# A change to a kernel

A Trainium2 kernel in raw Bass. Each change is traced through the code before it is run; then its result is given, and at the end why.

## The inputs

The reference program's inputs, by name, type and shape:

~~~text
L0_attn_x: float32 [4, 1024, 128]
L0_attn_Wqkv: float32 [128, 384]
L0_attn_Wo: float32 [128, 128]
L0_attn_conv_w: float32 [128, 7]
L0_ffn_gate_W: float32 [128, 8]
L0_ffn_W1: float32 [8, 128, 64]
L0_ffn_b1: float32 [8, 64]
L0_ffn_W2: float32 [8, 64, 128]
L0_ffn_b2: float32 [8, 128]
L0_ffn_Ws1: float32 [128, 64]
L0_ffn_bs1: float32 [64]
L0_ffn_Ws2: float32 [64, 128]
L0_ffn_bs2: float32 [128]
L0_ffn_route_scale: float32 []
~~~

## The kernel

This version passes the check below. Parts that the changes do not touch are left out, as marked.

~~~python
from contextlib import ExitStack
import numpy as np
import concourse.bass as bass
from concourse import mybir
F32 = mybir.dt.float32
BF16 = mybir.dt.bfloat16
ALU = mybir.AluOpType
ACT = mybir.ActivationFunctionType
AX_X = mybir.AxisListType.X
P = 128
HEADS = 8
HD = P // HEADS
TAPS = 7
EXPERTS = 8
HID = 64
T = 1024
NT = T // P
HALF = 512
TPH = HALF // P
# ... lines 20 to 34 left out
TERM_BUFS = 4
WARM_UP = 28
FILL_SUM = 12
FILL_FRONT = 5
CH = 5
N_DMA = 16
N_SHIFT_DMA = 16 * 2 * len(SHIFTS)
N_PSA_FULL, N_PSA_FREE = 16, 14
PSA_V_TOK, PSA_FK_TOK, PSA_SCORES, PSA_SCORES_T, PSA_X, PSA_K, PSA_Q, PSA_V = range(8)
PSA_AHEAD = 2 * 4
# ... lines 45 to 56 stand in the diff
    return upto(b, N_PSA_FULL, PSA_AHEAD + 2 * use + half + 1)
def psF_bank(u, use):
    return upto(u, N_FRONT + N_HIDDEN, use) % 2
def freed(b, use, half):
    return upto(b, N_PSA_FREE, PSA_AHEAD + 2 * (use - (use > PSA_SCORES_T)) + half + 1)
class Chain:
    def __init__(self, sem, per_batch):
        self.sem, self.per_batch = sem, per_batch
    def start(self, eng, b):
        self.eng, self.b, self.n = eng, b, 0
    def __call__(self, ins):
        self.n += 1
        ins.then_inc(self.sem, 1)
        self.eng.wait_ge(self.sem, upto(self.b, self.per_batch, self.n))
    def done(self):
        assert self.n == self.per_batch, (self.n, self.per_batch)
def block_kernel(nc, x, Wqkv, Wo, conv_w, gate_W, W1, b1, W2, b2, Ws1, bs1, Ws2, bs2, route_scale, out):
    B = x.shape[0]
    x_tok = x.rearrange("b (j p) c -> b p j c", p=P)
    out_tok = out.rearrange("b (j p) c -> b p j c", p=P)
    with ExitStack() as ctx:
        def sb(name, shape, dt=F32):
            return ctx.enter_context(nc.sbuf_tensor(name, shape, dt))
        def psum(name, shape, dt=F32):
            return ctx.enter_context(nc.psum_tensor(name, shape, dt))
        def sem(name):
# ... lines 83 to 102 stand in the diff
        rscale = sb("rscale", [P, 1])
        row_mean = sb("row_mean", [P, 1 + CH])
        x_in = sb("x_in", [P, NT, P])
# ... lines 106 to 129 left out
        xnT = sb("xnT", [P, T])
        kT = sb("kT", [P, PRE + T])
        vT = sb("vT", [P, VPRE + T])
        qT = sb("qT", [P, T])
        kexp, fkT = sb("kexp", [P, T]), sb("fkT", [P, T])
        qexp, fqT = sb("qexp", [P, T]), sb("fqT", [P, T])
        ksum = sb("ksum", [P, 1])
        kv = sb("kv", [P, P])
        prods = sb("prods", [P, 2 * QUADS, T])
        convT = sb("convT", [P, T])
        tapT = sb("tapT", [P, T])
        space = prods[:].rearrange("p a t -> p (a t)")
        n_terms = TERM_BUFS * NV * P
        terms = space[:, 0:n_terms].rearrange("p (a m c) -> p a m c", a=TERM_BUFS, m=NV)
        low_terms = space[:, n_terms:n_terms + T].rearrange("p (j c) -> p j c", c=P)
        hT = space[:, n_terms + T:n_terms + 2 * T]
# ... lines 146 to 157 stand in the diff
        psG = psum("psG", [P, 2, HALF])
        psH = psum("psH", [P, HALF])
        psY = psum("psY", [P, HALF])
        psF = psum("psF", [P, 2, HALF])
        wqkv_ld, conv_ld, wo_ld, ffn_ld = sem("wqkv_ld"), sem("conv_ld"), sem("wo_ld"), sem("ffn_ld")
        x_in_ld, x_res_ld, out_stored = sem("x_in_ld"), sem("x_res_ld"), [sem(f"out_stored{h}") for h in range(2)]
        pool_set, zeros_set, consts_ready = sem("pool_set"), sem("zeros_set"), sem("consts_ready")
        ident_ready = sem("ident_ready")
        w_zeroed, w_means, w_centred = sem("w_zeroed"), sem("w_means"), sem("w_centred")
        stats1 = sem("stats1")
        bn_done = sem("bn_done")
        ln1_ready, ln2_ready, ln3_ready, ln4_ready = sem("ln1_ready"), sem("ln2_ready"), sem("ln3_ready"), sem("ln4_ready")
        ln1_step, ln2_step, ln3_step, ln4_step = sem("ln1_step"), sem("ln2_step"), sem("ln3_step"), sem("ln4_step")
        xn_ready, xn_kept = sem("xn_ready"), sem("xn_kept")
        psA_full, psA_free, scores_read = sem("psA_full"), sem("psA_free"), sem("scores_read")
        k_feat, q_feat = sem("k_feat"), sem("q_feat")
        fk_ready, fq_ready = sem("fk_ready"), sem("fq_ready")
        kv_summed, kv_ready = sem("kv_summed"), sem("kv_ready")
        prod_ready, group_summed = sem("prod_ready"), sem("group_summed")
        logit_ready, prob_ready, softmax_step = sem("logit_ready"), sem("prob_ready"), sem("softmax_step")
        v_shifted, low_ready, low_used = sem("v_shifted"), sem("low_ready"), sem("low_used")
        pool_prod_ready = sem("pool_prod_ready")
        terms_ready, terms_summed = sem("terms_ready"), sem("terms_summed")
        conv_step, hT_ready, y_ready, yc_ready = sem("conv_step"), sem("hT_ready"), sem("y_ready"), sem("yc_ready")
# ... lines 182 to 190 stand in the diff
        conv_chain = Chain(conv_step, N_CONV_STEPS)
        def bank(tile):
            return tile // TPH, bass.ts(tile % TPH, P)
        def product(eng, s, q):
            off = TERMS[SLOTS * q + s]
            t0 = HALF if off == 512 else 0
            return eng.tensor_tensor(prods[:, QUADS * (s % 2) + q, t0:T], qT[:, t0:T],
                                     kT[:, PRE - off + t0:PRE - off + T], ALU.mult)
        def x2_of(u):
            return x2[:] if u < 2 * B - 2 else qexp[:].rearrange("p (j c) -> p j c", c=P)
# ... lines 201 to 207 stand in the diff
            if u < 2 * B - 2:
                return psF[:, psF_bank(u, N_FRONT + c), :]
            return (psF[:, 0, :], psF[:, 1, :], psY[:], psA[:, 0, :])[LAST_BANKS[last_chunk(u, c)]]
        def outputs(u):
            if u < 2 * B - 3:
                return psG[:, 0, :] if u % 2 else psY[:]
            return psY[:] if u == 2 * B - 1 else psA[:, u % 2, :]
        def output_tile(u, n):
            return (psH if u == 2 * B - 1 and n >= TPH // 2 else outputs(u))[:, bass.ts(n, P)]
# ... lines 217 to 223 stand in the diff
            sp.dma_start(x_in[:], x_tok[0]).then_inc(x_in_ld, 16)
            sp.dma_start(wqkv[:], Wqkv).then_inc(wqkv_ld, 16)
            sp.dma_start(cw[:], conv_w).then_inc(conv_ld, 16)
            sp.dma_start(wo[:], Wo).then_inc(wo_ld, 16)
            sp.dma_start(x_res[:], x_tok[0]).then_inc(x_res_ld, 16)
# ... lines 229 to 240 stand in the diff
            sp.dma_start(rscale[:], route_scale.rearrange("(a n) -> a n", a=1).to_broadcast([P, 1])).then_inc(ffn_ld, 16)
            def load_next(b):
                sp.wait_ge(xn_ready, upto(b, NT, NT))
                sp.dma_start(x_in[:], x_tok[b + 1]).then_inc(x_in_ld, 16)
            def load_residual(b):
                sp.wait_ge(x2_ready, upto(b, NT, 0))
                sp.dma_start(x_res[:], x_tok[b]).then_inc(x_res_ld, 16)
            def shift_v(b):
                sp.wait_ge(psA_free, freed(b, PSA_V_TOK, 1))
                for n, off in enumerate(SHIFTS):
                    sp.dma_start(v_shift[off:P, n], v_tok[0:P - off]).then_inc(v_shifted, 16)
                    sp.dma_start(v_shift[0:off, n, 1:NT], v_tok[P - off:P, 0:NT - 1]).then_inc(v_shifted, 16)
            def store(u):
                for part in end_parts(u):
                    sp.wait_ge(out_ready[u % 2], upto(u // 2, TPH, part[-1] + 1))
                    tiles = slice(u % 2 * TPH + part[0], u % 2 * TPH + part[-1] + 1)
                    sp.dma_start(out_tok[u // 2][:, tiles], y_out[:, tiles]).then_inc(out_stored[u % 2], 16)
# ... lines 258 to 266 left out
                if b:
                    store(2 * b - 2)
# ... lines 269 to 275 stand in the diff
            nc.gpsimd.memset(ident[:], 0.0)
            nc.gpsimd.memset(head_sel[:], 1.0)
            nc.gpsimd.memset(head_mask[:], 1.0)
            nc.gpsimd.memset(slot_sel[:], 0.0)
            nc.gpsimd.memset(gate_sel[:], 0.0)
            nc.gpsimd.memset(mask[:], 0.0).then_inc(pool_set, 1)
            pool.wait_ge(pool_set, 1)
            nc.gpsimd.affine_select(out=ident[:], in_=ident[:], compare_op=ALU.not_equal, fill=1.0, base=0,
                                    pattern=[[-1, P]], channel_multiplier=1).then_inc(ident_ready, 1)
            def constants():
                nc.gpsimd.affine_select(out=head_sel[:], in_=head_sel[:], compare_op=ALU.is_ge, fill=0.0, base=0,
                                        pattern=[[-HD, HEADS]], channel_multiplier=1)
                v = head_mask[:].rearrange("p (h d) -> p h d", h=HEADS)
                nc.gpsimd.affine_select(out=v, in_=v, compare_op=ALU.is_ge, fill=0.0, base=0,
                                        pattern=[[-HD, HEADS], [0, HD]], channel_multiplier=1).then_inc(pool_set, 1)
                pool.wait_ge(pool_set, 2)
                nc.gpsimd.affine_select(out=head_sel[:], in_=head_sel[:], compare_op=ALU.is_ge, fill=0.0, base=HD - 1,
                                        pattern=[[HD, HEADS]], channel_multiplier=-1)
                nc.gpsimd.affine_select(out=v, in_=v, compare_op=ALU.is_ge, fill=0.0, base=HD - 1,
                                        pattern=[[HD, HEADS], [0, HD]], channel_multiplier=-1).then_inc(pool_set, 1)
                pool.wait_ge(pool_set, 3)
# ... lines 297 to 300 left out
            def more_constants():
                for m, off in enumerate(TERMS):
# ... lines 303 to 305 left out
                    else:
                        nc.gpsimd.affine_select(out=v, in_=v, compare_op=ALU.is_ge, fill=-BIG, base=-off,
                                                pattern=[[P, NT], [0, HEADS]], channel_multiplier=1)
                for n, off in enumerate(SHIFTS):
# ... lines 310 to 321 stand in the diff
                pool.wait_ge(step, value)
                return nc.gpsimd.tensor_tensor(rstd[:, cols], var[:, cols], neg_half[:, cols], ALU.pow)
            def ln1(b):
# ... lines 325 to 327 left out
                nc.gpsimd.tensor_scalar(neg_mean[:, b % 3, :], mv[:, :, 0], -1.0, 0.0, ALU.mult, ALU.add)
                rstd_of(var1, mv[:, :, 1], 1.0, rstd1, ln1_step, upto(b, 2, 1), slice(0, NT)).then_inc(ln1_step, 1)
                pool.wait_ge(ln1_step, upto(b, 2, 2))
                nc.gpsimd.tensor_tensor(nmr1[:], neg_mean[:, b % 3, :], rstd1[:], ALU.mult).then_inc(ln1_ready, 1)
# ... lines 332 to 341 left out
            def conv_start(b):
# ... lines 343 to 348 left out
                conv_chain(nc.gpsimd.tensor_scalar(convT[:], vT[:, VPRE:VPRE + T], cw[:, TAPS - 1:TAPS], 0.0,
                                                   ALU.mult, ALU.add))
# ... lines 351 to 360 left out
            def ln3(u):
# ... lines 362 to 365 left out
                nc.gpsimd.tensor_tensor(nmr3[:, cols], neg_mean[:, u // 2 % 3, cols], rstd3[:, cols],
                                        ALU.mult).then_inc(ln3_ready, 1)
# ... lines 368 to 383 left out
            for b in range(B + 1):
                attn, ffn, more = b < B, b >= 1, b < B - 1
# ... lines 386 to 415 left out
        def _(act):
            def copy(dst, src):
                return nc.scalar.activation(dst, src, ACT.Copy)
            def evacuate(b, use, half, dst):
                act.wait_ge(psA_full, filled(b, use, half))
                copy(dst, psA[:, half, :]).then_inc(psA_free, 1)
# ... lines 422 to 428 left out
            def keep_normed(b):
                act.wait_ge(yc_ready, upto(b, 2, 0))
                copy(xn_res[:], xn[:]).then_inc(xn_kept, 1)
# ... lines 432 to 444 left out
            def features(b):
                act.wait_ge(psA_free, freed(b - 1, PSA_Q, 1))
                nc.scalar.activation(kexp[:], kT[:, PRE:PRE + T], ACT.Exp)
                nc.scalar.activation(fkT[:], kT[:, PRE:PRE + T], ACT.Relu).then_inc(k_feat, 1)
# ... lines 449 to 458 left out
            def scores(b):
                for half in range(2):
                    evacuate(b, PSA_SCORES, half, scoresT[:, bass.ts(half, HALF)])
# ... lines 462 to 466 left out
            def half_cols(u):
                return bass.ts(u % 2, HALF)
# ... lines 469 to 473 left out
            def norm3_squares(u):
                for n, j in enumerate(unit_tiles(u)):
                    act.wait_ge(x2_ready, upto(u, TPH, n + 1))
                    last = nc.scalar.activation(squares[:, j, :], x2_of(u)[:, j, :], ACT.Square,
                                                bias=neg_mean[:, u // 2 % 3, j:j + 1], accum_out=ss3[:, j:j + 1])
                last.then_inc(ss3_ready, 1)
            def normalise3(u):
                act.wait_ge(ln3_ready, u + 1)
                for j in unit_tiles(u):
                    last = nc.scalar.activation(xn3[:, j, :], x2_of(u)[:, j, :], ACT.Identity, bias=nmr3[:, j:j + 1],
                                                scale=rstd3[:, j:j + 1])
                last.then_inc(xn3_ready, 1)
# ... lines 486 to 495 stand in the diff
                                     ACT.Exp, scale=-1.0).then_inc(front_free, 1)
            def hidden(u, chunks):
                if u == 0:
# ... lines 499 to 515 stand in the diff
                for i, part in enumerate(end_parts(u)):
                    act.wait_ge(experts_summed, u + 1 + i)
                    for n in part:
# ... lines 519 to 522 left out
            def scale_outputs(u):
# ... lines 524 to 526 left out
                for j in range(TPH):
                    last = nc.scalar.activation(y_out[:, j, :], outputs(u)[:, bass.ts(j, P)], ACT.Copy,
# ... lines 529 to 536 left out
            for b in range(B + 1):
                attn, ffn, more = b < B, b >= 1, b < B - 1
                u0, u1 = 2 * b - 2, 2 * b - 1
                if attn:
                    if b == 0:
                        token_major_v(b)
                    if b == 0:
                        token_major_fk(b)
# ... lines 545 to 551 stand in the diff
                        hidden(u0, range(0, 2))
                    if more and b:
                        normalise1(b + 1, range(0, TPH))
                    scores(b)
                    if more:
# ... lines 557 to 570 stand in the diff
                    if ffn:
                        hidden(u1, range(0, 2))
                    if ffn:
                        norm4(u0)
                    if more:
                        evacuate_q(b + 1)
# ... lines 577 to 585 stand in the diff
                    norm2(2 * b)
                    if not more:
# ... lines 588 to 591 left out
                    if more:
                        evacuate_v(b + 1)
                    if more:
# ... lines 595 to 599 left out
                        if ffn:
                            norm4(u1)
# ... lines 602 to 618 stand in the diff
                    norm4(u1)
        @block.vector
        def _(dve):
            nc.vector.memset(w1[:, 4 * P:5 * P], 0.0).then_inc(w_zeroed, 1)
            nc.vector.memset(w2[:, 4, :], 0.0).then_inc(w_zeroed, 1)
            nc.vector.memset(hid[0:32, 4, :], 1.0)
            nc.vector.memset(hid[32:HID, 4, :], 0.0)
            nc.vector.memset(ksum_sel[:], 0.0).then_inc(zeros_set, 1)
            def stats(b):
# ... lines 628 to 632 left out
                for j in range(NT):
                    last = nc.vector.bn_aggr(mv[:, j, :], bn[:, j, :])
# ... lines 635 to 641 stand in the diff
                nc.vector.tensor_reduce(row_mean[:, 1:1 + CH], w2[:], AX_X, ALU.add).then_inc(w_means, 1)
                dve.wait_ge(w_means, 1)
                nc.vector.tensor_scalar(row_mean[:], row_mean[:], 1.0 / P, None, ALU.mult).then_inc(w_means, 1)
                dve.wait_ge(w_means, 2)
                nc.vector.tensor_scalar(wo[:], wo[:], row_mean[:, 0:1], None, ALU.subtract)
                nc.vector.tensor_tensor(w2[:], w2[:], row_mean[:, 1:1 + CH].unsqueeze(2).to_broadcast([P, CH, P]),
                                        ALU.subtract).then_inc(w_centred, 1)
# ... lines 649 to 665 left out
            def linear_state(b, beside):
                dve.wait_ge(fk_ready, upto(b, 1, 1))
                nc.vector.tensor_scalar(ksum_sel[:, 16:16 + HEADS], head_sel[:], ksum[:], None, ALU.mult)
                beside(0)
                dve.wait_ge(kv_summed, upto(b, 1, 1))
                nc.vector.tensor_tensor(kv[:], psY[:, 0:P], head_mask[:], ALU.mult).then_inc(kv_ready, 1)
                beside(1)
            def softmax_logits(b):
# ... lines 674 to 687 left out
                nc.vector.tensor_tensor(logit[:], logit[:], top[:].unsqueeze(2).to_broadcast([P, NT, NM, HEADS]),
                                        ALU.subtract).then_inc(logit_ready, 1)
# ... lines 690 to 706 left out
            def weigh(b, j, beside):
# ... lines 708 to 712 left out
                def term(m0, m1, src):
                    w = wgt[:, j, m0:m1, :].unsqueeze(3).to_broadcast([P, m1 - m0, HEADS, HD])
                    dst = terms[:, j % TERM_BUFS, m0:m1, :].rearrange("p m (h d) -> p m h d", d=HD)
                    return nc.vector.tensor_tensor(dst, src.rearrange("p m (h d) -> p m h d", d=HD), w, ALU.mult)
# ... lines 717 to 726 left out
            def add_conv(b, half):
                dve.wait_ge(terms_summed, upto(b, NT, TPH * (half + 1)))
                dve.wait_ge(conv_step, upto(b, N_CONV_STEPS, N_CONV_STEPS))
                cols = bass.ts(half, HALF)
                nc.vector.tensor_tensor(hT[:, cols], psH[:], convT[:, cols], ALU.add).then_inc(hT_ready, 1)
            def add_normed(b, half):
                dve.wait_ge(y_ready, upto(b, 2, half + 1))
                dve.wait_ge(xn_kept, upto(b, 1, 1))
                tiles = slice(half * TPH, (half + 1) * TPH)
                nc.vector.tensor_tensor(yc[:, tiles, :], psY[:].rearrange("p (j c) -> p j c", c=P),
                                        xn_res[:, tiles, :], ALU.add).then_inc(yc_ready, 1)
            def residual(u, beside=lambda n: None):
# ... lines 739 to 743 left out
                for j in range(half * TPH, (half + 1) * TPH):
                    nc.vector.scalar_tensor_tensor(out=x2_of(u)[:, j, :], in0=yc[:, j, :], scalar=rstd2[:, j:j + 1],
                                                   in1=x_res[:, j, :], op0=ALU.mult, op1=ALU.add).then_inc(x2_ready, 1)
# ... lines 747 to 761 stand in the diff
                        ins = ts(den_, gexp[:], 1.0, None, ALU.add)
                    elif n == 1:
                        ins = rec(sig, den_)
                    elif n == 2:
                        ins = ts(score, sig, rscale[:], None, ALU.mult)
                    elif n == 3:
                        ins = red(m1, score, AX_X, ALU.max)
                    elif n == 4:
                        ins = tt(eq, score, spread(m1), ALU.is_equal)
                    elif n == 5:
                        ins = tt(cand, eq, first_pref[:], ALU.mult)
                    elif n == 6:
                        ins = red(c1, cand, AX_X, ALU.max)
                    elif n == 7:
                        ins = tt(one1, cand, spread(c1), ALU.is_equal)
                    elif n == 8:
                        ins = nc.vector.scalar_tensor_tensor(out=rest, in0=one1, scalar=-BIG, in1=score,
                                                             op0=ALU.mult, op1=ALU.add)
                    elif n == 9:
                        ins = red(m2, rest, AX_X, ALU.max)
                    elif n == 10:
                        ins = tt(eq, rest, spread(m2), ALU.is_equal)
                    elif n == 11:
                        ins = tt(cand, eq, first_pref[:], ALU.mult)
                    elif n == 12:
                        ins = red(c2, cand, AX_X, ALU.max)
                    elif n == 13:
                        ins = tt(one2, cand, spread(c2), ALU.is_equal)
                    elif n == 14:
                        ins = tt(both, one1, one2, ALU.add)
                    elif n == 15:
                        ins = tt(both, both, score, ALU.mult)
                    elif n == 16:
# ... lines 795 to 814 stand in the diff
                for c in chunks:
                    dve.wait_ge(gate_spread, upto(u, 4, c + 1))
                    if u >= 2 * B - 2:
                        dve.wait_ge(hidden_free, upto(u, N_HIDDEN, c + 1))
                    nc.vector.tensor_tensor(hid[:, c, cols], hid[:, c, cols], psG[:, c % 2, :],
                                            ALU.mult).then_inc(gated, 1)
            def finish(u):
                if u >= 2:
                    dve.wait_ge(out_stored[u % 2], upto(u // 2, N_DMA, 0))
                for i, part in enumerate(end_parts(u)):
                    dve.wait_ge(ln4_ready, u + 1 + i)
                    for n in part:
                        j = u % 2 * TPH + n
                        nc.vector.scalar_tensor_tensor(out=y_out[:, j, :], in0=output_tile(u, n), scalar=rstd4[:, j:j + 1],
                                                       in1=x2_of(u)[:, j, :], op0=ALU.mult,
# ... lines 830 to 833 left out
            for b in range(B + 1):
                attn, ffn, more = b < B, b >= 1, b < B - 1
                u0, u1 = 2 * b - 2, 2 * b - 1
                if attn:
# ... lines 838 to 841 left out
                    if more:
# ... lines 843 to 847 left out
                def gate_step_of(u, first):
                    def beside(n):
                        if attn and ffn:
                            gates(u, (first + n,))
                    return beside
                if attn and not more:
# ... lines 854 to 856 left out
                if ffn:
                    residual(u1)
                if more:
                    products(b, 2, gate_step_of(u0, 0))
                if attn:
                    linear_state(b, gate_step_of(u0, 2 if more else 0))
# ... lines 863 to 869 stand in the diff
                    softmax_weights(b)
                    weigh_low(b)
# ... lines 872 to 878 stand in the diff
                                gate_hidden(u1, range(j - 5, j - 3))
                        if j == TPH:
# ... lines 881 to 884 left out
                    add_conv(b, 1)
                    if more:
# ... lines 887 to 893 stand in the diff
                        gate_hidden(u0, (c,))
                        done = step
                    gates(u1, range(done, N_GATE_STEPS))
# ... lines 897 to 901 left out
        def _(pe):
            def claim_psA(b, use, half):
                if use == PSA_X:
                    if b >= 0:
                        pe.wait_ge(scores_read, upto(b, 2, half + 1))
                elif use == PSA_V_TOK:
                    pe.wait_ge(psA_free, freed(b - 1, PSA_V, half))
                else:
                    pe.wait_ge(psA_free, freed(b, use - 1, half))
            def turn(b, use, src, later_half=None):
                for j in range(NT):
# ... lines 913 to 915 left out
                    if j % TPH == 0:
                        claim_psA(b, use, h)
                    ins = pe.transpose(psA[:, h, cols], src(j), ident[:])
                    if j % TPH == TPH - 1:
                        ins.then_inc(psA_full, 1)
            def project(b, use, part):
                for half in range(2):
                    claim_psA(b, use, half)
                    pe.matmul(psA[:, half, :], wqkv[:, bass.ts(part, P)], xnT[:, bass.ts(half, HALF)],
# ... lines 925 to 939 left out
            def linear_state(b, first):
                if not first:
                    pe.wait_ge(yc_ready, upto(b, 2, 0))
                pe.wait_ge(psA_free, freed(b, PSA_FK_TOK, 1))
                for j in range(NT):
                    ins = pe.matmul(psY[:, 0:P], fk_tok[:, j, :], v_tok[:, j, :], start=(j == 0), stop=(j == NT - 1))
                ins.then_inc(kv_summed, 1)
# ... lines 947 to 972 left out
            def low(b):
# ... lines 974 to 976 left out
                for j in range(NT):
                    dst = (psY if j // TPH else psH)[:, bass.ts(j % TPH, P)]
                    ins = pe.matmul(dst, fqT[:, bass.ts(j, P)], kv[:], start=True, stop=True)
                ins.then_inc(low_ready, 1)
            def sum_terms(b, j):
# ... lines 982 to 986 left out
                dst = psH[:, bass.ts(j % TPH, P)]
                pe.matmul(dst, low_terms[:, j, :], ident[:], is_transpose=True, start=True, stop=False)
                live = [m for m in range(NV) if TERMS[m] < P or TERMS[m] // P <= j]
                for m in live:
                    ins = pe.matmul(dst, terms[:, j % TERM_BUFS, m, :], ident[:], is_transpose=True,
                                    start=False, stop=(m == live[-1]))
                ins.then_inc(terms_summed, 1)
            def output(b, half):
# ... lines 995 to 997 left out
                elif b:
                    pe.wait_ge(out_scaled, b)
                for j in range(TPH * half, TPH * (half + 1)):
                    ins = pe.matmul(psY[:, bass.ts(j % TPH, P)], hT[:, bass.ts(j, P)], wo[:], start=True, stop=True)
# ... lines 1002 to 1004 left out
            def half_cols(u):
                return bass.ts(u % 2, HALF)
            def turn_x3(u):
                if u == 2 * B - 2:
                    pe.wait_ge(hT_ready, 2 * B)
                elif u == 2 * B - 1:
                    pe.wait_ge(front_free, upto(u, N_FRONT, 0))
                elif u:
                    pe.wait_ge(hidden_free, upto(u, N_HIDDEN, -1))
                pe.wait_ge(xn3_ready, u + 1)
                for n, j in enumerate(unit_tiles(u)):
                    ins = pe.transpose(front(u, X3)[:, bass.ts(n, P)], xn3[:, j, :], ident[:])
                ins.then_inc(front_full, 1)
            def gate_logits(u):
                if u == 2 * B - 2:
                    pe.wait_ge(yc_ready, 2 * B)
# ... lines 1021 to 1032 stand in the diff
                    k = last_chunk(u, c)
                    if k in (2, 3):
                        pe.wait_ge(front_free, upto(u + 1, N_FRONT, 2))
                    elif k > 3:
                        before = max(i for i in range(k) if LAST_BANKS[i] == LAST_BANKS[k])
                        pe.wait_ge(hidden_free, upto(2 * B - 2, N_HIDDEN, before + 1))
# ... lines 1039 to 1045 stand in the diff
                if 0 < u < 2 * B - 1:
                    pe.wait_ge(gated, upto(u, 4, 0))
# ... lines 1048 to 1071 stand in the diff
                        if n == tiles[0] and c < CH - 1:
                            pe.wait_ge(gated, upto(u, 4, c + 1))
                        ins = pe.matmul(output_tile(u, n), hid[:, c, bass.ts(j, P)], w2[:, c, :],
                                        start=(c == CH - 1), stop=(c == CH - 2))
                    if n in [part[-1] for part in end_parts(u)]:
                        ins.then_inc(experts_summed, 1)
            def keep_busy(n, bank=psH):
                for k in range(n):
                    pe.transpose(bank[:, bass.ts(k % TPH, P)], ident[:], ident[:])
            pe.wait_ge(ident_ready, 1)
            keep_busy(WARM_UP, psG[:, 0, :])
# ... lines 1083 to 1087 left out
            for b in range(B + 1):
                attn, ffn, more = b < B, b >= 1, b < B - 1
                u0, u1 = 2 * b - 2, 2 * b - 1
                if attn:
                    if b == 0:
                        token_major_v(b)
                        token_major_fk(b)
                        pe.wait_ge(consts_ready, 1)
# ... lines 1096 to 1105 stand in the diff
                    keep_busy(FILL_SUM)
                    sum_heads(b, 2)
                    if ffn:
# ... lines 1109 to 1115 stand in the diff
                    if ffn:
                        turn_x3(u1)
                        gates_expert_major(u0)
                    if more:
                        turn_x(b + 1)
                    if ffn:
# ... lines 1122 to 1128 stand in the diff
                        hidden(u1, range(0, 2))
                    if b == 0:
                        project_q(b + 1)
                    if ffn:
                        experts_out(u0)
# ... lines 1134 to 1140 stand in the diff
                                spread_gates(u1, range(2 * (j - 5), 2 * (j - 4)))
                        if more:
                            if j == 1 and b:
# ... lines 1144 to 1150 left out
                    if more:
                        token_major_v(b + 1)
                        token_major_fk(b + 1)
                    if ffn:
                        experts_out(u1, range(TPH if more else TPH - 1))
                else:
# ... lines 1157 to 1179 stand in the diff
                    experts_out(u0, (1,))
                    spread_gates(u1, (2,))
                    experts_out(u0, (2,))
# ... lines 1183 to 1203 left out
~~~

## The check

Each version is built for the chip and then run in the instruction-level simulator with its race detector on. The run must end, and the outputs must be finite and agree with the reference within bounds. A version can fail by a data race, a semaphore race, a deadlock, NaN or inf, wrong values, a read of memory that it has not written, or a refusal by the build. The simulator fills memory that was never written with NaN and refuses most reads of bytes that still belong to an earlier tile.

## Change 1, to the kernel above

~~~diff
--- before.py
+++ after.py
@@ -45,12 +45,12 @@
 N_PRODUCTS = (4, 6, 8)
 N_SOFTMAX_STEPS = 5
 N_CONV_STEPS = 2 * TAPS - 1
-N_FRONT = 3
-N_HIDDEN = 4
-X3, C4, LOGITS = range(N_FRONT)
-N_GATE_STEPS = 24
-LAST_BANKS = (0, 1, 2, 3, 0, 1, 2, 0)
-LAST_GATE_STEPS = (12, 15, 18, 21)
+N_FRONT = 2
+N_HIDDEN = CH
+X3, LOGITS = range(N_FRONT)
+N_GATE_STEPS = 19
+LAST_BANKS = (0, 1, 2, 3, 0, 1, 2, 0, 1, 2)
+LAST_GATE_STEPS = (10, 13, 15, 17)
 def upto(b, per_batch, n):
     return b * per_batch + n
 def filled(b, use, half):
@@ -83,20 +83,20 @@
             return ctx.enter_context(nc.semaphore(name))
         ctx.enter_context(nc.allow_non_contiguous_dma(reason="small bias vectors"))
         ident = sb("ident", [P, P])
-        identb = sb("identb", [P, P], BF16)
         head_sel = sb("head_sel", [P, HEADS])
         head_mask = sb("head_mask", [P, P])
         slot_sel = sb("slot_sel", [P, SLOTS, 32])
         ksum_sel = sb("ksum_sel", [P, 32])
         mask = sb("mask", [P, NT, NM, HEADS])
         first_pref = sb("first_pref", [P, TPH, EXPERTS])
-        gate_sel = sb("gate_sel", [24, 4, P], BF16)
+        gate_sel = sb("gate_sel", [EXPERTS, 4, P])
         table_load = sb("table_load", [P, 1])
         neg_half = sb("neg_half", [P, NT])
         wqkv = sb("wqkv", [P, 3 * P])
         wo = sb("wo", [P, P])
         cw = sb("cw", [P, TAPS])
         w1 = sb("w1", [P, CH * P])
+        gw = sb("gw", [P, EXPERTS])
         w2 = sb("w2", [P, CH, P])
         b1c = sb("b1c", [P, 4])
         bs1c = sb("bs1c", [P, 1])
@@ -146,12 +146,10 @@
         scoresT = space[:, 7 * T:8 * T]
         assert n_terms + 2 * T <= 8 * T
         x3T = sb("x3T", [P, T])
-        gate_shared = sb("gate_shared", [P, T])
         gexp = sb("gexp", [P, TPH, EXPERTS])
-        gtmp = [sb(f"gtmp{i}", [P, TPH, EXPERTS]) for i in range(10)]
+        gtmp = [sb(f"gtmp{i}", [P, TPH, EXPERTS]) for i in range(9)]
         gmax = [sb(f"gmax{i}", [P, TPH]) for i in range(6)]
-        gparts = sb("gparts", [P, TPH, 3, EXPERTS], BF16)
-        gT = sb("gT", [24, 2, HALF], BF16)
+        gate_w = sb("gate_w", [P, 2, TPH, EXPERTS])
         hid = sb("hid", [P, CH, T])
         y_out = sb("y_out", [P, NT, P])
         psA = psum("psA", [P, 2, HALF])
@@ -182,9 +180,9 @@
         ss2_ready, x2_ready, ss3_ready, xn3_ready = sem("ss2_ready"), sem("x2_ready"), sem("ss3_ready"), sem("xn3_ready")
         front_full, front_free = sem("front_full"), sem("front_free")
         hidden_full, hidden_free = sem("hidden_full"), sem("hidden_free")
-        gates_turned, shared_ready = sem("gates_turned"), sem("shared_ready")
+        gates_turned, gate_rows_ready = sem("gates_turned"), sem("gate_rows_ready")
         gate_spread, gated = sem("gate_spread"), sem("gated")
-        gate_step, gT_ready, experts_summed = sem("gate_step"), sem("gT_ready"), sem("experts_summed")
+        gate_step, experts_summed = sem("gate_step"), sem("experts_summed")
         ss4_ready, out_scaled = sem("ss4_ready"), sem("out_scaled")
         out_ready = [sem(f"out_ready{h}") for h in range(2)]
         softmax_chain = Chain(softmax_step, N_SOFTMAX_STEPS)
@@ -201,7 +199,7 @@
         def front(u, use):
             if u < 2 * B - 2:
                 return psF[:, psF_bank(u, use), :]
-            return psY[:] if use == C4 else psH[:]
+            return psY[:] if use == LOGITS else psH[:]
         def last_chunk(u, c):
             return N_HIDDEN * (u - (2 * B - 2)) + c
         def hidden_bank(u, c):
@@ -217,7 +215,7 @@
         def end_parts(u):
             return [range(0, TPH // 2), range(TPH // 2, TPH)] if u == 2 * B - 1 else [range(TPH)]
         def turned_gates(u):
-            return (psG[0:24, 1, :] if u < 2 * B - 1 else psH[0:24, :]).bitcast(BF16)[:, 0:HALF]
+            return psG[0:EXPERTS, 1, :] if u < 2 * B - 1 else psH[0:EXPERTS, :]
         block = ctx.enter_context(nc.Block())
         @block.sync
         def _(sp):
@@ -229,12 +227,11 @@
             sp.wait_ge(w_zeroed, 2)
             sp.dma_start(w1[:, 0:EXPERTS * HID].rearrange("d (e h) -> d e h", e=EXPERTS),
                          W1.rearrange("e d h -> d e h")).then_inc(ffn_ld, 16)
-            sp.dma_start(w1[:, 4 * P:4 * P + EXPERTS], gate_W).then_inc(ffn_ld, 16)
+            sp.dma_start(gw[:], gate_W).then_inc(ffn_ld, 16)
             sp.dma_start(w1[:, 4 * P + HID:5 * P], Ws1).then_inc(ffn_ld, 16)
             sp.dma_start(w2[:, 0:4, :], W2.rearrange("(c e) h n -> (e h) c n", e=2)).then_inc(ffn_ld, 16)
-            for part in range(3):
-                sp.dma_start(w2[8 * part:8 * part + 8, 4, :], b2).then_inc(ffn_ld, 16)
-            sp.dma_start(w2[24:25, 4, :], bs2.rearrange("(a n) -> a n", a=1)).then_inc(ffn_ld, 16)
+            sp.dma_start(w2[0:EXPERTS, 4, :], b2).then_inc(ffn_ld, 16)
+            sp.dma_start(w2[EXPERTS:EXPERTS + 1, 4, :], bs2.rearrange("(a n) -> a n", a=1)).then_inc(ffn_ld, 16)
             sp.dma_start(w2[HID:P, 4, :], Ws2).then_inc(ffn_ld, 16)
             sp.dma_start(b1c[:], b1.rearrange("(c e) h -> (e h) c", e=2)).then_inc(ffn_ld, 16)
             sp.dma_start(bs1c[HID:P, :], bs1.rearrange("(h a) -> h a", a=1)).then_inc(ffn_ld, 16)
@@ -269,7 +266,7 @@
             store(2 * B - 1)
             for half in range(2):
                 sp.wait_ge(out_stored[half], upto(B, N_DMA, half * N_DMA))
-        N_FFN_LD = 16 * 12
+        N_FFN_LD = 16 * 10
         @block.gpsimd
         def _(pool):
             nc.gpsimd.memset(neg_half[:], -0.5)
@@ -310,12 +307,11 @@
                     nc.gpsimd.memset(v_shift[0:off, n, 0, :], 0.0)
                 for e in range(EXPERTS):
                     nc.gpsimd.memset(first_pref[:, :, e:e + 1], float(EXPERTS - e))
-                for part in range(3):
-                    v = gate_sel[:].rearrange("r c (a n) -> r c a n", a=2)
-                    nc.gpsimd.affine_select(out=v, in_=v, compare_op=ALU.not_equal, fill=1.0, base=-EXPERTS * part,
-                                            pattern=[[-2, 4], [-1, 2], [0, HID]],
-                                            channel_multiplier=1).then_inc(pool_set, 1)
-                    pool.wait_ge(pool_set, 4 + part)
+                v = gate_sel[:].rearrange("r c (a n) -> r c a n", a=2)
+                nc.gpsimd.affine_select(out=v, in_=v, compare_op=ALU.not_equal, fill=1.0, base=0,
+                                        pattern=[[-2, 4], [-1, 2], [0, HID]],
+                                        channel_multiplier=1).then_inc(pool_set, 1)
+                pool.wait_ge(pool_set, 4)
                 nc.gpsimd.memset(neg_half[0:1, 0:1], -0.5).then_inc(consts_ready, 1)
             def rstd_of(var, src, scale, rstd, step, value, cols):
                 nc.gpsimd.tensor_scalar(var[:, cols], src, scale, EPS, ALU.mult, ALU.add).then_inc(step, 1)
@@ -486,10 +482,8 @@
             def evacuate_x3(u):
                 act.wait_ge(front_full, upto(u, N_FRONT, 1))
                 copy(x3T[:, half_cols(u)], front(u, X3)).then_inc(front_free, 1)
-            def gate_logits(u):
+            def gate_exps(u):
                 act.wait_ge(front_full, upto(u, N_FRONT, 2))
-                copy(gate_shared[:, half_cols(u)], front(u, C4)).then_inc(front_free, 1)
-                act.wait_ge(front_full, upto(u, N_FRONT, 3))
                 if u:
                     act.wait_ge(gate_step, upto(u - 1, N_GATE_STEPS, 1))
                 nc.scalar.activation(gexp[:], front(u, LOGITS)[:, 0:TPH * EXPERTS].rearrange("p (j e) -> p j e", e=EXPERTS),
@@ -499,17 +493,12 @@
                     act.wait_ge(ffn_ld, N_FFN_LD)
                 for c in chunks:
                     act.wait_ge(hidden_full, upto(u, N_HIDDEN, c + 1))
-                    nc.scalar.activation(hid[:, c, half_cols(u)], hidden_bank(u, c), ACT.Gelu,
-                                         bias=b1c[:, c:c + 1]).then_inc(hidden_free, 1)
-            def shared_hidden(u):
-                nc.scalar.activation(hid[HID:P, 4, half_cols(u)], gate_shared[HID:P, half_cols(u)], ACT.Gelu,
-                                     bias=bs1c[HID:P, :]).then_inc(shared_ready, 1)
-            def gates_expert_major(u):
+                    rows, bias = (slice(HID, P), bs1c) if c == CH - 1 else (slice(0, P), b1c[:, c:c + 1])
+                    nc.scalar.activation(hid[rows, c, half_cols(u)], hidden_bank(u, c)[rows, :], ACT.Gelu,
+                                         bias=bias[rows, :]).then_inc(hidden_free, 1)
+            def gate_rows(u):
                 act.wait_ge(gates_turned, u + 1)
-                copy(gT[:, u % 2, :], turned_gates(u)).then_inc(gT_ready, 1)
-            def gate_rows(u):
-                act.wait_ge(gT_ready, u + 1)
-                copy(hid[0:24, 4, half_cols(u)], gT[:, u % 2, :]).then_inc(shared_ready, 1)
+                copy(hid[0:EXPERTS, 4, half_cols(u)], turned_gates(u)).then_inc(gate_rows_ready, 1)
             def norm4(u):
                 if u == 2 * B - 1:
                     act.wait_ge(ln4_step, u - 1)
@@ -545,7 +534,7 @@
                     if ffn:
                         evacuate_x3(u0)
                     if ffn:
-                        gate_logits(u0)
+                        gate_exps(u0)
                     keep_normed(b)
                     if ffn:
                         norm3_squares(u1)
@@ -557,14 +546,12 @@
                         normalise1(b + 1, range(TPH if b else 0, NT))
                     if ffn:
                         normalise3(u1)
-                        hidden(u0, range(2, 4))
-                        shared_hidden(u0)
-                        gates_expert_major(u0)
+                        hidden(u0, range(2, CH))
                         gate_rows(u0)
                         evacuate_x3(u1)
                     exponentials(b)
                     if ffn:
-                        gate_logits(u1)
+                        gate_exps(u1)
                     if more:
                         evacuate_x(b + 1)
                         evacuate_k(b + 1)
@@ -577,9 +564,7 @@
                     if ffn:
                         scale_outputs(u0)
                     if ffn:
-                        hidden(u1, range(2, 4))
-                        shared_hidden(u1)
-                        gates_expert_major(u1)
+                        hidden(u1, range(2, CH))
                         gate_rows(u1)
                     if more:
                         features(b + 1)
@@ -602,17 +587,14 @@
                 else:
                     evacuate_x3(u0)
                     norm3_squares(u1)
-                    gate_logits(u0)
+                    gate_exps(u0)
                     normalise3(u1)
                     evacuate_x3(u1)
-                    gate_logits(u1)
-                    shared_hidden(u0)
-                    gates_expert_major(u0)
-                    hidden(u0, range(0, 4))
+                    gate_exps(u1)
+                    hidden(u0, range(0, 3))
                     gate_rows(u0)
-                    hidden(u1, range(0, 4))
-                    gates_expert_major(u1)
-                    shared_hidden(u1)
+                    hidden(u0, range(3, CH))
+                    hidden(u1, range(0, CH))
                     gate_rows(u1)
                     norm4(u0 - 1)
                     norm4(u0)
@@ -635,7 +617,6 @@
                 last.then_inc(stats1, 1)
             def centre_weights():
                 dve.wait_ge(consts_ready, 1)
-                nc.vector.tensor_copy(identb[:], ident[:])
                 dve.wait_ge(wo_ld, 16)
                 nc.vector.tensor_reduce(row_mean[:, 0:1], wo[:], AX_X, ALU.add)
                 dve.wait_ge(ffn_ld, N_FFN_LD)
@@ -747,15 +728,15 @@
                     beside(j % TPH)
             def gates(u, steps):
                 bc = [P, TPH, EXPERTS]
-                den_, sig, score, eq, cand, one1, rest, one2, both, g = (t[:] for t in gtmp)
+                den_, sig, score, eq, cand, one1, rest, one2, both = (t[:] for t in gtmp)
                 m1, c1, m2, c2, msum, mrec = (t[:] for t in gmax)
                 tt, ts, red = nc.vector.tensor_tensor, nc.vector.tensor_scalar, nc.vector.tensor_reduce
-                rec, copy = nc.vector.reciprocal, nc.vector.tensor_copy
+                rec = nc.vector.reciprocal
                 def spread(t):
                     return t.unsqueeze(2).to_broadcast(bc)
                 for n in steps:
                     if n == 0:
-                        dve.wait_ge(front_free, upto(u, N_FRONT, 3))
+                        dve.wait_ge(front_free, upto(u, N_FRONT, 2))
                     if n or u:
                         dve.wait_ge(gate_step, upto(u, N_GATE_STEPS, n))
                     if n == 0:
@@ -795,20 +776,8 @@
                         ins = tt(msum, m1, m2, ALU.add)
                     elif n == 17:
                         ins = rec(mrec, msum)
-                    elif n == 18:
-                        ins = tt(g, both, spread(mrec), ALU.mult)
-                    elif n == 19:
-                        if u:
-                            dve.wait_ge(gates_turned, u)
-                        ins = copy(gparts[:, :, 0, :], g)
-                    elif n == 20:
-                        ins = tt(rest, g, gparts[:, :, 0, :], ALU.subtract)
-                    elif n == 21:
-                        ins = copy(gparts[:, :, 1, :], rest)
-                    elif n == 22:
-                        ins = tt(cand, rest, gparts[:, :, 1, :], ALU.subtract)
                     else:
-                        ins = copy(gparts[:, :, 2, :], cand)
+                        ins = tt(gate_w[:, u % 2], both, spread(mrec), ALU.mult)
                     ins.then_inc(gate_step, 1)
             def gate_hidden(u, chunks):
                 cols = bass.ts(u % 2, HALF)
@@ -863,7 +832,7 @@
                     if b == 0:
                         dve.wait_ge(consts_ready, 2)
                     if ffn:
-                        gates(u0, range(4 if more else 2, 24))
+                        gates(u0, range(4 if more else 2, N_GATE_STEPS))
                     softmax_logits(b)
                     if ffn:
                         gate_hidden(u0, range(0, 4))
@@ -872,7 +841,8 @@
                     for j in range(NT):
                         def two_gate_steps(n):
                             if ffn and j < TPH:
-                                gates(u1, range(2 * (3 * j + n), 2 * (3 * j + n + 1)))
+                                first = 2 * (3 * j + n)
+                                gates(u1, range(first, min(first + 2, N_GATE_STEPS)))
                         weigh(b, j, two_gate_steps)
                         if ffn:
                             if j in (5, 7):
@@ -887,7 +857,7 @@
                         key_features(b + 1)
                     add_normed(b, 1)
                 else:
-                    gates(u0, range(0, 24))
+                    gates(u0, range(0, N_GATE_STEPS))
                     done = 0
                     for c, step in enumerate(LAST_GATE_STEPS):
                         gates(u1, range(done, step))
@@ -1021,12 +991,9 @@
                 elif u < 2 * B - 2 and u:
                     pe.wait_ge(hidden_free, upto(u, N_HIDDEN, 0))
                 pe.wait_ge(front_free, upto(u, N_FRONT, 1))
-                pe.matmul(front(u, C4), w1[:, 4 * P:5 * P], x3T[:, half_cols(u)], start=True, stop=True).then_inc(front_full, 1)
-            def turn_logits(u):
-                pe.wait_ge(front_free, upto(u, N_FRONT, 2))
                 for n, j in enumerate(unit_tiles(u)):
-                    ins = pe.transpose(front(u, LOGITS)[:, bass.ts(n, EXPERTS)], gate_shared[0:EXPERTS, bass.ts(j, P)],
-                                       ident[0:EXPERTS, 0:EXPERTS])
+                    ins = pe.matmul(front(u, LOGITS)[:, bass.ts(n, EXPERTS)], x3T[:, bass.ts(j, P)], gw[:],
+                                    start=True, stop=True)
                 ins.then_inc(front_full, 1)
             def hidden(u, chunks):
                 for c in chunks:
@@ -1039,7 +1006,7 @@
                     elif c >= 2 or k >= 0:
                         pe.wait_ge(hidden_free, upto(u, N_HIDDEN, c - 1))
                     else:
-                        pe.wait_ge(front_free, upto(u, N_FRONT, c + 2))
+                        pe.wait_ge(front_free, upto(u, N_FRONT, c + 1))
                     pe.matmul(hidden_bank(u, c), w1[:, bass.ts(c, P)], x3T[:, half_cols(u)],
                               start=True, stop=True).then_inc(hidden_full, 1)
             def gates_expert_major(u):
@@ -1048,24 +1015,25 @@
                 pe.wait_ge(gate_step, upto(u, N_GATE_STEPS, N_GATE_STEPS))
                 dst = turned_gates(u)
                 for n in range(TPH):
-                    ins = pe.transpose(dst[:, bass.ts(n, P)], gparts[:, n].rearrange("p a e -> p (a e)"), identb[:])
+                    ins = pe.transpose(dst[:, bass.ts(n, P)], gate_w[:, u % 2, n, :], ident[:])
                 ins.then_inc(gates_turned, 1)
             def spread_gates(u, chunks):
                 for c in chunks:
                     if c == 0 and u % 2 == 0 and 0 < u < 2 * B - 2:
                         pe.wait_ge(out_ready[1], upto(u // 2, TPH, 0))
                     if c < 2:
-                        pe.wait_ge(gT_ready, u + 1)
+                        pe.wait_ge(gate_rows_ready, u + 1)
                     if c >= 2 or u == 2 * B - 1:
                         pe.wait_ge(gated, upto(u, 4, c - 1))
-                    pe.matmul(psG[:, c % 2, :], gate_sel[:, c, :], gT[:, u % 2, :], start=True, stop=True).then_inc(gate_spread, 1)
+                    pe.matmul(psG[:, c % 2, :], gate_sel[:, c, :], hid[0:EXPERTS, 4, half_cols(u)],
+                              start=True, stop=True).then_inc(gate_spread, 1)
             def experts_out(u, tiles=range(TPH)):
                 if u >= 2 * B - 3:
                     pe.wait_ge(scores_read, 2 * B)
                 elif u % 2 == 0:
                     pe.wait_ge(low_used, u // 2 + 2)
-                pe.wait_ge(hidden_free, upto(u, N_HIDDEN, 4))
-                pe.wait_ge(shared_ready, upto(u, 2, 2))
+                pe.wait_ge(hidden_free, upto(u, N_HIDDEN, CH))
+                pe.wait_ge(gate_rows_ready, u + 1)
                 for n in tiles:
                     j = u % 2 * TPH + n
                     for c in (CH - 1, *range(CH - 1)):
@@ -1096,10 +1064,9 @@
                     sum_heads(b, 0)
                     if ffn:
                         turn_x3(u0)
+                    linear_state(b, b == 0)
+                    if ffn:
                         gate_logits(u0)
-                    linear_state(b, b == 0)
-                    if ffn:
-                        turn_logits(u0)
                     sum_heads(b, 1)
                     if ffn:
                         hidden(u0, range(0, 2))
@@ -1109,7 +1076,7 @@
                         hidden(u0, (2,))
                     turn_scores(b)
                     if ffn:
-                        hidden(u0, (3,))
+                        hidden(u0, (3, 4))
                     low(b)
                     if b == 0:
                         pe.wait_ge(w_centred, 1)
@@ -1122,7 +1089,6 @@
                         spread_gates(u0, range(0, 2))
                         gate_logits(u1)
                         spread_gates(u0, range(2, 4))
-                        turn_logits(u1)
                     if more:
                         project_k(b + 1)
                     if ffn:
@@ -1134,7 +1100,7 @@
                     for j in range(NT):
                         if ffn:
                             if j == 2:
-                                hidden(u1, range(2, 4))
+                                hidden(u1, range(2, CH))
                             if j == 4:
                                 gates_expert_major(u1)
                             if j in (5, 6):
@@ -1157,23 +1123,20 @@
                     spare = psA[:, 0, :]
                     turn_x3(u0)
                     experts_out(u0 - 1, range(TPH - 1, TPH))
+                    keep_busy(FILL_FRONT, spare)
                     gate_logits(u0)
-                    keep_busy(FILL_FRONT, spare)
-                    turn_logits(u0)
                     hidden(u0, range(0, 2))
                     turn_x3(u1)
                     keep_busy(FILL_FRONT, spare)
                     gate_logits(u1)
-                    keep_busy(FILL_FRONT, spare)
-                    turn_logits(u1)
-                    hidden(u0, range(2, 4))
+                    hidden(u0, range(2, CH))
                     gates_expert_major(u0)
                     spread_gates(u0, range(0, 2))
                     hidden(u1, (0,))
                     spread_gates(u0, (2,))
                     hidden(u1, (1,))
                     spread_gates(u0, (3,))
-                    hidden(u1, range(2, 4))
+                    hidden(u1, range(2, CH))
                     gates_expert_major(u1)
                     experts_out(u0, (0,))
                     spread_gates(u1, range(0, 2))
~~~

### Trace

**Step 1. The diff, hunk by hunk.**
- Constants: `N_FRONT` 3→2, `N_HIDDEN` 4→5, 24→19 gate steps, new `LAST_BANKS` (10 entries) and `LAST_GATE_STEPS`.
- Buffers: `gw` and fp32 `gate_w` added; `gate_sel` becomes fp32 with 8 rows; `identb`, `gate_shared`, `gparts`, `gT` and one `gtmp` go.
- Semaphores: `shared_ready` and `gT_ready` go, `gate_rows_ready` comes.
- `front`: last-unit LOGITS in psY, X3 in psH. `turned_gates`: fp32, 8 rows.
- SP: `gw` load, one `b2` load, `bs2` to row 8, `N_FFN_LD` 160.
- Pool: one `gate_sel` select.
- ACT: shared chunk becomes hidden chunk 4; `gate_rows` reads PSUM directly.
- DVE: splitting steps dropped; step 18 writes `gate_w[:, u % 2]`.
- PE: logits by direct matmul; `linear_state` precedes `gate_logits`; hidden 4 added; spread reads `hid[0:EXPERTS, 4]`.

**Step 2. Loads.** The `ffn_ld` DMAs are w1, gw, Ws1, W2, b2, bs2, Ws2, b1, bs1, rscale: ten, so 160 is the full count. In w2 chunk 4, rows 0-7 are b2, row 8 is bs2, rows 9-63 zero and 64-127 Ws2. `hid` rows 8-31 are 1.0, so row 8 gives bs2 once and rows 9-31 multiply zeros, still zero after mean subtraction. PE's first read of `gw` is at b=1, after `pe.wait_ge(w_centred, 1)`, and DVE raised that only after `ffn_ld` reached 160.

**Step 3. Constants on Pool.** The select is zero at p = 2c+a, giving a 1 there for 64 columns, so expert row 2c+a spreads over its half. Waits 1 to 3 precede it, and its own increment meets 4.

**Step 4. psF rotation.** The bank is (7u+index)%2: X3 0, logits 1, chunks 2-6.
- `turn_x3(1)`: index 7 follows index 5 (chunk 3 of unit 0). The wait is `upto(1,5,-1)` = 4, exactly that chunk.
- `gate_logits(1)`: index 8 follows 6 (chunk 4); wait 5.
- Chunk 0 waits `front_free` 2u+1, chunk 1 waits 2u+2: X3 and logits respectively.
- Chunk 4 waits 5u+3, chunk 2 freed. The rotation is closed at each place.

**Step 5. Last units.** psF chunks 0 and 1 of 2B-2 wait for chunks 3 and 4 of 2B-3, whose banks are 0 and 1. k=2 (psY) and k=3 (psA half 0) wait `front_free` 4B, both units' logits evacuated. k=4..9 wait for k=0,1,2,4,5,6: each is the previous user of its bank. `experts_out(u0)` writes psA half 0 only after `hidden_free` covers all five chunks. k=9 leaves psY before `experts_out(u1)` for the same reason. `turn_x3(u1)` reuses psH after `upto(u,2,0)`; logits of u1 reuse psY after 2u+1, which includes unit u0's logits. The transposed gates of u1 in psH follow X3's evacuation through that same wait.

**Step 6. Gate chain.** Steady u0: products give steps 0-1, linear_state 2-3, then 4-18. Without `more`, 0-1 then 2-18. For u1, `first` runs 0,2,..,22: 18 gives one step, 20 and 22 give empty ranges; total 19. The last unit stops at 10, 13, 15, 17, then 17-18. Step 18 lands in the `else`. The dropped `gates_turned` wait guarded `gparts`. May `gate_w[:, u % 2]` be overwritten while PE still transposes u-2? DVE earlier ran `gate_hidden(u-2)`, waiting on `gate_spread`, which PE raises after `gate_rows_ready`, itself after `gates_turned`. That chain closes it.

**Step 7. Hid row hazards.** `gate_rows(u)` overwrites rows read by spread and experts of u-2. It waits for `gates_turned`, issued on PE after `experts_out(u-2)`; the Trainium skill's TensorE page states that matmuls start and complete in program order. For the last pair, tile 3 of `experts_out(u0 - 1)` precedes everything of u1. Chunk 4's rows 64-127 likewise wait on a later PE matmul. Steady `gate_hidden` has no `hidden_free` wait, but spread requires `gate_rows_ready`, and ACT issues `hidden(u, range(2, CH))` first; ACT is strict FIFO.

**Step 8. Spread banks.** psG bank 1 holds the transposed gates. Chunk 1 writes it after `gate_rows_ready`, so the copy is done. Before the transpose, PE waits `gated` 4u for 0<u<2B-1. For u=2B-1, chunks 0 and 1 wait 4u-1 and 4u: both banks read.

**Step 9. New blocking on PE.** Hidden 4 needs ACT to have done chunk 2, before `low(b)`. ACT first does `scores`, `normalise1(b+1)`, `normalise3(u1)`. Could these need `low`? ACT's `exponentials(b)` follows them, and `softmax_weights` precedes `weigh_low` on DVE, so in the passing order they cannot depend on work after `softmax_weights`. Pool cannot read PSUM, so it does not read what `low` writes. No cycle is visible.
For u1, hidden 4 at j=2 waits for ACT past `norm4(u0)`, `evacuate_q` and `scale_outputs(u0)`. `experts_out(u0)` precedes the loop. The q projection for b>0 and Pool's place for ln4 are in lines left out; the `j == 1` hook precedes j=2. Nothing printed closes a cycle.

**Step 10. linear_state before gate_logits.** It waits for `yc_ready` 2b and the fk evacuation, neither needing gate work. DVE's step 0 waits for logits, but PE's route to them does not need `kv_ready`. At the end, ACT's `gate_rows(u0)` needs PE past k=4, which needs only chunk 0 freed; ACT frees chunks 0-2 first. It advances.

**Step 11. Operands.** The transpose takes fp32 [128,8] to [8,128] with fp32 identity, four slices filling 512 columns. Spread uses K=8 from partition 0 on both operands. The logits matmul gives [128 tokens, 8] in disjoint columns, each with `start=True`; nothing accumulates, so cleared bits lose nothing. Activation on rows 64-127 has bias on the same rows, loaded before `ffn_ld` 160. SBUF shrinks.

**Step 12. Weighing.** No race or wrong count emerges. The riskiest new access is chunk 4's bank reuse with its earlier PE block; `pe.wait_ge(hidden_free, upto(u, N_HIDDEN, c - 1))` orders the bytes, and ACT's order makes the wait reachable. Remaining doubt is a cycle through omitted Pool lines. The forecast is that it passes.

Verdict before the run: it passes the check (chance of passing: 85 in 100).

### Result

The version passed the check. It also gave the right result on a Trainium2 chip.

## Why change 1 passed

A near version failed with a data race:

~~~text
RaceCondition: Single-core race (core 0)
READ(kT) without proper synchronization with prior op WRITE(kT) which is Pool instruction #25, but this READ is only synchronized with Pool instructions through #21.
Prior Instruction I-189 :  PL Memset out=[dt.float32@kT_set:[[1536, 128], [1, 512]]] mode=Const constant=0 
Current Instruction I-247 :  PL TensorTensor out=[dt.float32@prods_set+5120:[[8192, 128], [1, 1024]]] in=[dt.float32@qT_set:[[1024, 128], [1, 1024]], dt.float32@kT_set+511:[[1536, 128], [1, 1024]]] op=AluOpType.mult  update:S[pool_prod_ready]++1
~~~

From that version to this one:

~~~diff
--- before.py
+++ after.py
@@ -310,5 +310,7 @@
                 v = gate_sel[:].rearrange("r c (a n) -> r c a n", a=2)
                 nc.gpsimd.affine_select(out=v, in_=v, compare_op=ALU.not_equal, fill=1.0, base=0,
-                                        pattern=[[-2, 4], [-1, 2], [0, HID]], channel_multiplier=1)
+                                        pattern=[[-2, 4], [-1, 2], [0, HID]],
+                                        channel_multiplier=1).then_inc(pool_set, 1)
+                pool.wait_ge(pool_set, 4)
                 nc.gpsimd.memset(neg_half[0:1, 0:1], -0.5).then_inc(consts_ready, 1)
             def rstd_of(var, src, scale, rstd, step, value, cols):
~~~

The place most easily broken is the Pool constant setup. Before the change, a loop of three selects each raised `pool_set`, with waits for 4, 5 and 6. The new code has one select, and it keeps `.then_inc(pool_set, 1)` and `pool.wait_ge(pool_set, 4)`.

The near version had neither line. Its message names a Pool memset of `kT` (#25, columns 0 to 511) and a Pool multiply that reads `kT` from column 511. They overlap in column 511, which agrees with `PRE - off` at offset 1. The read was ordered only through Pool #21. The printed lines do not show which wait covers #21. The later increment of `consts_ready` can help only if Pool waits for it before the read, directly or through an engine that did; no printed Pool line waits for it, and the message shows that no such path reached #25.

So the wait looked like part of the select, yet it also ordered Pool's earlier memset before Pool's later read. With value 4 kept, the race is gone. The memset's own line is left out, so its place before the select is likely, not shown.

The rule, from the message, is that the race detector does not take an earlier issue on Pool as completion; it wants a wait that covers the earlier instruction, or an explicit drain. The Trainium skill's GPSIMD page asks for such a wait where a Pool instruction reads partitions that a different core wrote; here both instructions span the same 128 partitions, so that page alone does not say that a chip would read stale bytes. The near version on a chip: not run.

The trace in hindsight. Step 3 checked the deciding lines, "its own increment meets 4", but only as a count; it did not ask which earlier Pool writes that wait also orders, so the `kT` memset went unmentioned. Steps 4 and 5 carry the bank reuse, and their counts hold on recount: 4, 5, 4B, and predecessors 0, 1, 2, 4, 5, 6. Steps 6 and 9 rest partly on left-out lines: how often `products` and `weigh` call `beside`, and the Pool order behind ln3 and ln4. The result settles step 12's doubt: no cycle through the omitted Pool lines stops the run.

To carry over. When a change collapses a Pool loop whose instructions increment and wait on Pool's own semaphore, check which earlier Pool writes the last wait also ordered before later Pool reads, not only whether the count still matches.
